# Row-tiled attention scores with a compact masked query, a separate buffer for the expert phase, and a later split between the two attention phases

A Trainium2 kernel in raw Bass, reviewed for correctness before it was run.

## The reference

~~~python
import numpy as np
import jax
import jax.numpy as jnp
def _softmax(x, axis=-1):
    return jax.nn.softmax(x, axis=axis)
def _gelu(x):
    return jax.nn.gelu(x, approximate=True)
def _silu(x):
    return jax.nn.silu(x)
def _sigmoid(x):
    return jax.nn.sigmoid(x)
def _layernorm(x, axis=-1, eps=1e-05):
    m = jnp.mean(x, axis=axis, keepdims=True)
    v = jnp.var(x, axis=axis, keepdims=True)
    return (x - m) / jnp.sqrt(v + eps)
def _scatter_add(tgt, idx, src, axis=0):
    return tgt.at[idx].add(src)
def _segment_sum(src, seg, n):
    return jax.ops.segment_sum(src, seg, n)
kernel_name = 'mk_prb_d1_jaxref_r4_7ad9c8'
def setup_inputs(seed: int=0):
    np.random.seed(seed)
    _w = jnp.asarray
    def _L0_attn_setup():
        import jax, jax.numpy as jnp
        import numpy as np
        D_MODEL = 256
        N_HEADS = 16
        HEAD_DIM = D_MODEL // N_HEADS
        WINDOW = 128
        LOCAL_BLOCK = 64
        LATENT_TOKENS = 64
        LATENT_D = 64
        LATENT_HEADS = 4
        LATENT_HD = LATENT_D // LATENT_HEADS
        NEG = -1000000000.0
        def _local_attention(q, k, v):
            B, H, S, hd = q.shape
            bs = min(S, max(WINDOW, LOCAL_BLOCK))
            nb = S // bs
            w = WINDOW
            L = bs + w - 1
            k_pad = jnp.pad(k, ((0, 0), (0, 0), (w - 1, 0), (0, 0)))
            v_pad = jnp.pad(v, ((0, 0), (0, 0), (w - 1, 0), (0, 0)))
            starts = jnp.arange(nb) * bs
            idx = starts[:, None] + jnp.arange(L)[None, :]
            kb = k_pad[:, :, idx]
            vb = v_pad[:, :, idx]
            qb = q.reshape(B, H, nb, bs, hd)
            q_pos = starts[:, None] + jnp.arange(bs)[None, :]
            k_gpos = starts[:, None] + jnp.arange(L)[None, :] - (w - 1)
            dist = q_pos[:, :, None] - k_gpos[:, None, :]
            allowed = (dist > 0) & (dist <= w) & (k_gpos[:, None, :] >= 0)
            scale = 1.0 / np.sqrt(hd)
            scores = jnp.einsum('bhnqd,bhnkd->bhnqk', qb, kb) * scale
            scores = jnp.where(allowed, scores, NEG)
            attn = jax.nn.softmax(scores, axis=-1)
            attn = jnp.where(allowed.any(-1)[None, None, :, :, None], attn, 0.0)
            out = jnp.einsum('bhnqk,bhnkd->bhnqd', attn, vb)
            return out.reshape(B, H, S, hd)
        key = jax.random.key(seed)
        ks = jax.random.split(key, 14)
        B, S = (2, 1024)
        s = 0.02
        f32 = jnp.float32
        return {'x': jax.random.normal(ks[0], (B, S, D_MODEL), f32), 'qkv_w': jax.random.normal(ks[1], (D_MODEL, 3 * D_MODEL), f32) * s, 'qkv_b': jnp.zeros((3 * D_MODEL,), f32), 'rq_w': jax.random.normal(ks[2], (D_MODEL, LATENT_D), f32) * s, 'rq_b': jnp.zeros((LATENT_D,), f32), 'rkv_w': jax.random.normal(ks[3], (D_MODEL, 2 * LATENT_D), f32) * s, 'rkv_b': jnp.zeros((2 * LATENT_D,), f32), 'rout_w': jax.random.normal(ks[4], (LATENT_D, D_MODEL), f32) * s, 'rout_b': jnp.zeros((D_MODEL,), f32), 'out_w': jax.random.normal(ks[5], (D_MODEL, D_MODEL), f32) * s, 'out_b': jnp.zeros((D_MODEL,), f32), 'gl_w': jax.random.normal(ks[6], (HEAD_DIM, 1), f32) * s, 'gr_w': jax.random.normal(ks[7], (HEAD_DIM, 1), f32) * s}
    _L0_attn_in = _L0_attn_setup()
    def _L0_ffn_setup():
        import jax, jax.numpy as jnp
        import numpy as np
        B, S, H = (2, 512, 256)
        E, F, K = (64, 128, 8)
        G, TG = (8, 4)
        SCALE = 2.5
        F_SH = 128
        def _gate(x, gate_w, gate_bias):
            scores = jax.nn.sigmoid(x @ gate_w.T)
            sc = scores + gate_bias[None, :]
            T = x.shape[0]
            group_scores = jax.lax.top_k(sc.reshape(T, G, E // G), 2)[0].sum(-1)
            _, gidx = jax.lax.top_k(group_scores, TG)
            gmask = jnp.zeros((T, G), sc.dtype).at[jnp.arange(T)[:, None], gidx].set(1.0)
            smask = jnp.repeat(gmask, E // G, axis=1)
            masked = jnp.where(smask > 0, sc, -jnp.inf)
            _, tidx = jax.lax.top_k(masked, K)
            tw = jnp.take_along_axis(scores, tidx, axis=1)
            tw = tw / (tw.sum(-1, keepdims=True) + 1e-20)
            return (tidx, tw * SCALE)
        key = jax.random.key(seed)
        ks = jax.random.split(key, 9)
        def w(k, shape, fan_in):
            return jax.random.normal(k, shape, jnp.float32) / np.float32(np.sqrt(fan_in))
        return {'hidden_states': jax.random.normal(ks[0], (B, S, H), jnp.float32), 'gate_w': w(ks[1], (E, H), H), 'gate_bias': jax.random.normal(ks[2], (E,), jnp.float32) * 0.01, 'We_gate': w(ks[3], (E, H, F), H), 'We_up': w(ks[4], (E, H, F), H), 'We_down': w(ks[5], (E, F, H), F), 'Ws_gate': w(ks[6], (H, F_SH), H), 'Ws_up': w(ks[7], (H, F_SH), H), 'Ws_down': w(ks[8], (F_SH, H), F_SH)}
    _L0_ffn_in = _L0_ffn_setup()
    _d = {'L0_attn_x': _L0_attn_in['x'], 'L0_attn_qkv_w': _L0_attn_in['qkv_w'], 'L0_attn_qkv_b': _L0_attn_in['qkv_b'], 'L0_attn_rq_w': _L0_attn_in['rq_w'], 'L0_attn_rq_b': _L0_attn_in['rq_b'], 'L0_attn_rkv_w': _L0_attn_in['rkv_w'], 'L0_attn_rkv_b': _L0_attn_in['rkv_b'], 'L0_attn_rout_w': _L0_attn_in['rout_w'], 'L0_attn_rout_b': _L0_attn_in['rout_b'], 'L0_attn_out_w': _L0_attn_in['out_w'], 'L0_attn_out_b': _L0_attn_in['out_b'], 'L0_attn_gl_w': _L0_attn_in['gl_w'], 'L0_attn_gr_w': _L0_attn_in['gr_w'], 'L0_ffn_gate_w': _L0_ffn_in['gate_w'], 'L0_ffn_gate_bias': _L0_ffn_in['gate_bias'], 'L0_ffn_We_gate': _L0_ffn_in['We_gate'], 'L0_ffn_We_up': _L0_ffn_in['We_up'], 'L0_ffn_We_down': _L0_ffn_in['We_down'], 'L0_ffn_Ws_gate': _L0_ffn_in['Ws_gate'], 'L0_ffn_Ws_up': _L0_ffn_in['Ws_up'], 'L0_ffn_Ws_down': _L0_ffn_in['Ws_down']}
    _x0 = _d['L0_attn_x']
    _d['L0_attn_x'] = jax.random.normal(jax.random.fold_in(jax.random.key(seed), 1), (4, 1024, 256), dtype=_x0.dtype)
    del _x0
    return _d
def reference(L0_attn_x, L0_attn_qkv_w, L0_attn_qkv_b, L0_attn_rq_w, L0_attn_rq_b, L0_attn_rkv_w, L0_attn_rkv_b, L0_attn_rout_w, L0_attn_rout_b, L0_attn_out_w, L0_attn_out_b, L0_attn_gl_w, L0_attn_gr_w, L0_ffn_gate_w, L0_ffn_gate_bias, L0_ffn_We_gate, L0_ffn_We_up, L0_ffn_We_down, L0_ffn_Ws_gate, L0_ffn_Ws_up, L0_ffn_Ws_down):
    def _L0_attn_ref(x, qkv_w, qkv_b, rq_w, rq_b, rkv_w, rkv_b, rout_w, rout_b, out_w, out_b, gl_w, gr_w):
        import jax, jax.numpy as jnp
        import numpy as np
        D_MODEL = 256
        N_HEADS = 16
        HEAD_DIM = D_MODEL // N_HEADS
        WINDOW = 128
        LOCAL_BLOCK = 64
        LATENT_TOKENS = 64
        LATENT_D = 64
        LATENT_HEADS = 4
        LATENT_HD = LATENT_D // LATENT_HEADS
        NEG = -1000000000.0
        def _local_attention(q, k, v):
            B, H, S, hd = q.shape
            bs = min(S, max(WINDOW, LOCAL_BLOCK))
            nb = S // bs
            w = WINDOW
            L = bs + w - 1
            k_pad = jnp.pad(k, ((0, 0), (0, 0), (w - 1, 0), (0, 0)))
            v_pad = jnp.pad(v, ((0, 0), (0, 0), (w - 1, 0), (0, 0)))
            starts = jnp.arange(nb) * bs
            idx = starts[:, None] + jnp.arange(L)[None, :]
            kb = k_pad[:, :, idx]
            vb = v_pad[:, :, idx]
            qb = q.reshape(B, H, nb, bs, hd)
            q_pos = starts[:, None] + jnp.arange(bs)[None, :]
            k_gpos = starts[:, None] + jnp.arange(L)[None, :] - (w - 1)
            dist = q_pos[:, :, None] - k_gpos[:, None, :]
            allowed = (dist > 0) & (dist <= w) & (k_gpos[:, None, :] >= 0)
            scale = 1.0 / np.sqrt(hd)
            scores = jnp.einsum('bhnqd,bhnkd->bhnqk', qb, kb) * scale
            scores = jnp.where(allowed, scores, NEG)
            attn = jax.nn.softmax(scores, axis=-1)
            attn = jnp.where(allowed.any(-1)[None, None, :, :, None], attn, 0.0)
            out = jnp.einsum('bhnqk,bhnkd->bhnqd', attn, vb)
            return out.reshape(B, H, S, hd)
        B, S, D = x.shape
        qkv = x @ qkv_w + qkv_b
        q, k, v = jnp.split(qkv, 3, axis=-1)
        def heads(t):
            return t.reshape(B, S, N_HEADS, HEAD_DIM).transpose(0, 2, 1, 3)
        local = _local_attention(heads(q), heads(k), heads(v))
        chunk = -(-S // min(LATENT_TOKENS, S))
        nlat = S // chunk
        pooled = x.reshape(B, nlat, chunk, D).mean(axis=2)
        chunk_ids = jnp.arange(S) // chunk
        rq = (x @ rq_w + rq_b).reshape(B, S, LATENT_HEADS, LATENT_HD).transpose(0, 2, 1, 3)
        rkv = pooled @ rkv_w + rkv_b
        rk, rv = jnp.split(rkv, 2, axis=-1)
        rk = rk.reshape(B, nlat, LATENT_HEADS, LATENT_HD).transpose(0, 2, 1, 3)
        rv = rv.reshape(B, nlat, LATENT_HEADS, LATENT_HD).transpose(0, 2, 1, 3)
        lscale = 1.0 / np.sqrt(LATENT_HD)
        lscores = jnp.einsum('bhsd,bhld->bhsl', rq, rk) * lscale
        lat_allowed = jnp.arange(nlat)[None, :] < chunk_ids[:, None]
        lscores = jnp.where(lat_allowed[None, None], lscores, NEG)
        lattn = jax.nn.softmax(lscores, axis=-1)
        lattn = jnp.where(lat_allowed.any(-1)[None, None, :, None], lattn, 0.0)
        lat_out = jnp.einsum('bhsl,bhld->bhsd', lattn, rv)
        lat_out = lat_out.transpose(0, 2, 1, 3).reshape(B, S, LATENT_D)
        remote = lat_out @ rout_w + rout_b
        remote_h = remote.reshape(B, S, N_HEADS, HEAD_DIM).transpose(0, 2, 1, 3)
        gate = jax.nn.sigmoid(local @ gl_w + remote_h @ gr_w)
        mixed = gate * local + (1.0 - gate) * remote_h
        mixed = mixed.transpose(0, 2, 1, 3).reshape(B, S, D)
        return mixed @ out_w + out_b
    def _L0_ffn_ref(hidden_states, gate_w, gate_bias, We_gate, We_up, We_down, Ws_gate, Ws_up, Ws_down):
        import jax, jax.numpy as jnp
        import numpy as np
        B, S, H = (2, 512, 256)
        E, F, K = (64, 128, 8)
        G, TG = (8, 4)
        SCALE = 2.5
        F_SH = 128
        def _gate(x, gate_w, gate_bias):
            scores = jax.nn.sigmoid(x @ gate_w.T)
            sc = scores + gate_bias[None, :]
            T = x.shape[0]
            group_scores = jax.lax.top_k(sc.reshape(T, G, E // G), 2)[0].sum(-1)
            _, gidx = jax.lax.top_k(group_scores, TG)
            gmask = jnp.zeros((T, G), sc.dtype).at[jnp.arange(T)[:, None], gidx].set(1.0)
            smask = jnp.repeat(gmask, E // G, axis=1)
            masked = jnp.where(smask > 0, sc, -jnp.inf)
            _, tidx = jax.lax.top_k(masked, K)
            tw = jnp.take_along_axis(scores, tidx, axis=1)
            tw = tw / (tw.sum(-1, keepdims=True) + 1e-20)
            return (tidx, tw * SCALE)
        b, s, h = hidden_states.shape
        x = hidden_states.reshape(-1, h).astype(jnp.float32)
        tidx, tw = _gate(x, gate_w, gate_bias)
        T = x.shape[0]
        w_dense = jnp.zeros((T, E), tw.dtype).at[jnp.arange(T)[:, None], tidx].add(tw)
        def body(acc, ws):
            wg, wu, wdn, cw = ws
            hmid = jax.nn.silu(x @ wg) * (x @ wu)
            return (acc + cw[:, None] * (hmid @ wdn), None)
        y, _ = jax.lax.scan(body, jnp.zeros_like(x), (We_gate, We_up, We_down, w_dense.T))
        y = y.reshape(b, s, h)
        shared = jax.nn.silu(hidden_states @ Ws_gate) * (hidden_states @ Ws_up) @ Ws_down
        return y + shared
    x = L0_attn_x
    xn = _layernorm(x, axis=-1)
    x = x + _L0_attn_ref(xn, L0_attn_qkv_w, L0_attn_qkv_b, L0_attn_rq_w, L0_attn_rq_b, L0_attn_rkv_w, L0_attn_rkv_b, L0_attn_rout_w, L0_attn_rout_b, L0_attn_out_w, L0_attn_out_b, L0_attn_gl_w, L0_attn_gr_w) + _L0_ffn_ref(xn, L0_ffn_gate_w, L0_ffn_gate_bias, L0_ffn_We_gate, L0_ffn_We_up, L0_ffn_We_down, L0_ffn_Ws_gate, L0_ffn_Ws_up, L0_ffn_Ws_down)
    return x
_drawn_inputs = setup_inputs
def setup_inputs(seed=0):
    import zlib
    import numpy as np
    out = dict(_drawn_inputs(seed))
    spreads = {'L0_attn_qkv_b': (0.0, 0.665),
     'L0_attn_rq_b': (0.0, 0.8),
     'L0_attn_rkv_b': (0.0, 0.8),
     'L0_attn_rout_b': (0.0, 0.679),
     'L0_attn_out_b': (0.0, 0.1)}
    factors = {'L0_attn_qkv_w': 8.0,
     'L0_attn_rq_w': 8.0,
     'L0_attn_rkv_w': 8.0,
     'L0_attn_rout_w': 8.0,
     'L0_attn_out_w': 2.966,
     'L0_attn_gl_w': 8.0,
     'L0_attn_gr_w': 8.0}
    for name, (base, spread) in spreads.items():
        noise = np.random.default_rng([zlib.crc32(name.encode()), seed]).standard_normal(out[name].shape)
        drawn = base * np.exp(spread * noise) if base else spread * noise
        out[name] = jnp.asarray(drawn.astype(out[name].dtype))
    for name, factor in factors.items():
        out[name] = (out[name] * factor).astype(out[name].dtype)
    return out
~~~

## The kernel before

This version passed the check below.

Parts that the change does not touch are left out, as marked.

~~~python
from contextlib import ExitStack
import concourse.bass as bass
import concourse.mybir as mybir
from concourse.alu_op_type import AluOpType as ALU
ACT = mybir.ActivationFunctionType
AX_X = mybir.AxisListType.X
F32 = mybir.dt.float32
I32 = mybir.dt.int32
U32 = mybir.dt.uint32
BF16 = mybir.dt.bfloat16
P = 128
B, S, D = 4, 1024, 256
T = B * S
NB = T // P
BPS = S // P
DC = D // P
H, HD = 16, 16
HPC = P // HD
NPAIR = H // 2
LD, LH = 64, 4
LHD = LD // LH
VA = HD + 2
UQ = P // 2
WIN = P + UQ
PV = 4 * VA
NLAT = 64
CH = S // NLAT
LPB = P // CH
PPC = NPAIR // DC
E, F, K = 64, 128, 8
G, TG = 8, 4
EPG = E // G
SCALE = 2.5
TILES = (T * K + E * (P - 1)) // P // 4 * 4 + 4
SLOTS = TILES * P
PAIRS = TILES // 2
PE_ROUND = 8
XS, YS = 4, 4
ROW = 272
META = K + 1
HOME = T * K + 2 * YS * P
NX = 4
XN = 8
PER = NB // NX
FIRST = 18
OWN_ROWS, PAST_ROWS = 3, 2
MIX = 5
QT = -(-TILES // P)
RING = 8
WE = 3 * D
ROWS = 4
ROUND = 2.0 ** 23
MANY = 9
ZROWS = 2
TROWS = 8
TBLK = P // TROWS
EPD = P // TBLK
SCATTER_HALVES = 30
FILL = 3e38
EPS = 1e-5
NEG = -1e30
FLOOR = -1e20
TINY = 1e-30
def build(nc, A, out):
    with ExitStack() as ctx:
        def sb(name, shape, dt=F32):
            return ctx.enter_context(nc.sbuf_tensor(name, shape, dt))
        def ps(name, shape):
            return ctx.enter_context(nc.psum_tensor(name, shape, F32))
        def sem(name):
            return ctx.enter_context(nc.semaphore(name))
        x_all = sb("x_all", [P, NB, D])
        xT_all = sb("xT_all", [P, NB, DC, P])
        wqk = sb("wqk", [P, DC, 2 * D])
        wv = sb("wv", [P, DC, H, HD + 1])
        wrq = sb("wrq", [P, DC, 2 * LD])
        wrkv = sb("wrkv", [P, DC, 2 * LD])
        wout = sb("wout", [P, DC, D])
        wrout = sb("wrout", [P, D + H])
        wsg = sb("wsg", [P, DC, F])
        wsu = sb("wsu", [P, DC, F])
        wsd = sb("wsd", [F, D])
        gateT = sb("gateT", [P, DC, E])
        bqk = sb("bqk", [P, 2 * DC])
        bv = sb("bv", [P, H, HD + 1])
        brq = sb("brq", [P, 1])
        brk = sb("brk", [P, 1])
        brv = sb("brv", [P, LD])
        bout = sb("bout", [P, D])
        gl = sb("gl", [P, HD])
        gr = sb("gr", [P, HD])
        ident = sb("ident", [P, P])
        own_head = sb("own_head", [P, HPC])
        rk_head = sb("rk_head", [P, LH])
        masks = sb("masks", [P, 2, 2 * WIN])
        lat_wide = sb("lat_wide", [P, NLAT - LPB + NLAT])
        eps = sb("eps", [P, 1])
        stats = sb("stats", [P, NB, 6])
        mean = sb("mean", [P, NB])
        mdif = sb("mdif", [P, NB])
        var = sb("var", [P, NB])
        std = sb("std", [P, NB])
        rstd = sb("rstd", [P, NB])
        shared_mem = sb("shared_mem", [P, 5 * NB * E])
        table = lambda n: shared_mem[:, n * NB * E:(n + 1) * NB * E].rearrange("p (t e) -> p t e", t=NB)
        ra_t, rb_t, scores_t, sc_t = (table(n) for n in (0, 1, 3, 4))
        assert RING * WE <= 3 * NB * E
        ring_gu = shared_mem[:, 0:RING * 2 * D].rearrange("p (r c n) -> p r c n", r=RING, c=DC)
        ring_d = shared_mem[:, RING * 2 * D:RING * WE].rearrange("p (r n) -> p r n", r=RING)
# ... lines 110 to 116 left out
        slot8 = meta[:, :, 0:K]
        row_at = sb("row_at", [P, YS, 2])
        own_slot = sb("own_slot", [P, 2, 2])
        nth_slot = sb("nth_slot", [P, K])
        row_nth = sb("row_nth", [P, 2])
        row_idx = sb("row_idx", [P, YS, 2], U32)
        nth_parts = sb("nth_parts", [P, 2, K])
        slot_idx = sb("slot_idx", [P, NB, K], U32)
# ... lines 125 to 127 left out
        lat_rows = table(2).rearrange("p t e -> p (t e)")[:, 4 * P:8 * P]
        tail_zeros = shared_mem[:, 3 * NB * E - TROWS * ROW:3 * NB * E]
        tail_at = sb("tail_at", [P, EPD])
        tail_own = sb("tail_own", [P, EPD])
        tail_idx = sb("tail_idx", [P, E // EPD], U32)
        total_row = sb("total_row", [1, 1], I32)
        sel_b = sb("sel_b", [P, NB, E], BF16)
        per_e = sb("per_e", [P, 6, E])
        tile_no_i = sb("tile_no_i", [P, QT], I32)
        tile_no = sb("tile_no", [P, QT])
        tile_e = sb("tile_e", [P, QT])
        tile_ei = sb("tile_ei", [P, QT], I32)
        expert_row = sb("expert_row", [1, QT * P], I32)
        pair_row = sb("pair_row", [1, QT * P // 2], I32)
        ends_row = sb("ends_row", [1, E], I32)
        x_out_st = sb("x_out_st", [P, 2, ROW])
        idx_st = sb("idx_st", [P, ROWS, K], U32)
        xTs = sb("xTs", [P, DC, P])
        qT = sb("qT", [P, DC, P])
        qz = sb("qz", [P, DC, 2, HPC, UQ])
        kT = sb("kT", [P, DC, 2 * P])
        va = sb("va", [P, 2, H, VA])
        v_mid = sb("v_mid", [P, NPAIR, PV])
        oa = sb("oa", [P, H, VA])
        rqT = sb("rqT", [P, P])
        pick = sb("pick", [P, 2 * P - 1], BF16)
        count = sb("count", [P, E], BF16)
        chunk_of = sb("chunk_of", [P, 3 * NLAT])
        brkz = sb("brkz", [P, LH])
        rkz = sb("rkz", [P, LH, B, NLAT])
        rv = sb("rv", [P, B, LH, LHD + 1])
        sm_mem = sb("sm", [P, 8 * D])
        nmax = sb("nmax", [P, 4, 2])
        pr_mem = sb("pr", [P, 8 * D])
        prT_mem = sb("prT", [P, 8 * P])
        sm, pr = (m[:, 0:8 * WIN].rearrange("p (a b t) -> p a b t", a=4, b=2) for m in (sm_mem, pr_mem))
        mask = pr_mem[:, 8 * WIN:10 * WIN]
        prT = prT_mem[:, 0:6 * P].rearrange("p (j a t) -> p j a t", j=2, a=3)
        lsm, lneg = (small[:, n, :].rearrange("p (h n) -> p h n", h=LH) for n in range(2))
# ... lines 167 to 174 left out
        remote_z = sb("remote_z", [P, D + H])
        remote = remote_z[:, 0:D].rearrange("p (h d) -> p h d", h=H)
        den1 = sb("den1", [P, H])
        met = sb("met", [1, 4])
        rec = sb("rec", [P, H])
        zl = sb("zl", [P, H])
        z = sb("z", [P, H])
        tz = sb("tz", [P, H])
        dif = sb("dif", [P, H, HD])
        gate_rows = dif[0:E].rearrange("p h d -> p (h d)")
        rc_t = sm_mem[:].rearrange("p (t e) -> p t e", e=E)
        tile_cmp = sm_mem[:, 0:QT * E].rearrange("p (q e) -> p q e", e=E)
        wv_in = pr_mem[:, 0:2 * D].rearrange("p (c n) -> p c n", c=DC)
        bv_in = pr_mem[:, 2 * D:3 * D]
        gate_mul = pr_mem[:, 3 * D:5 * D]
        more_mem = qz[:].rearrange("p c u h t -> p (c u h t)")
        xs = [m.rearrange("p (a d) -> p a d", a=2) for m in
              [pr_mem[:, n * 2 * ROW:(n + 1) * 2 * ROW] for n in range(XS - 1)] + [more_mem[:, 0:2 * ROW]]]
        ys = [m.rearrange("p (a d) -> p a d", a=2) for m in
              [sm_mem[:, n * 2 * D:(n + 1) * 2 * D] for n in range(2)] +
              [more_mem[:, 4 * D + n * 2 * D:4 * D + (n + 1) * 2 * D] for n in range(2)]]
        xsT = sm_mem[:, 4 * D:8 * D].rearrange("p (j a c t) -> p j a c t", j=2, a=2, c=DC)
        sgT, hT = (prT_mem[:, n * 4 * P:(n + 1) * 4 * P].rearrange("p (j a t) -> p j a t", j=2, a=2)
                   for n in range(2))
        wt = [sb(f"wt{n}", [P, 2, DC, 2 * F]) for n in range(2)]
        zeros = wt[1][:].rearrange("p a c n -> p (a c n)")
        xn_st = sm_mem[:].rearrange("p (j d) -> p j d", j=XN)
        mixedT = sb("mixedT", [P, DC, P])
        tg = sb("tg", [F, P])
        sg = sb("sg", [F, P])
        hs = sb("hs", [F, P])
        first_row = tg
        hsT = sb("hsT", [F, P])
        psQ = ps("psQ", [P, 512])
        psV = ps("psV", [P, 512])
        psS = ps("psS", [P, 2, 512])
        psT = ps("psT", [P, 2, 512])
        psM = ps("psM", [P, 512])
        psO = ps("psO", [P, 512])
        turn_banks = (psT[:, 0, :], psT[:, 1, :], psM[:], psO[:])
        rank_banks = (psS[:, 0, :], psS[:, 1, :], psT[:, 0, :], psT[:, 1, :])
        logit_banks = (psS[:, 0, :], psS[:, 1, :], psQ[:], psV[:])
        x_in = [sem(f"x_in{n}") for n in range(NX)]
        w_in = sem("w_in")
# ... lines 219 to 335 left out
        slot_rows = nc.dram_tensor("slot_rows", (SLOTS + E * P, ROW), F32, kind="Internal").ap()
        home_rows = nc.dram_tensor("home_rows", (HOME, D), F32, kind="Internal").ap()
        xn_tiles = nc.dram_tensor("xn_tiles", (NB, P, D), F32, kind="Internal").ap()
# ... lines 339 to 344 left out
        W_ALL = 16 * 20
        block = ctx.enter_context(nc.Block())
        @block.sync
        def _(sp):
# ... lines 349 to 404 left out
            def clear_unused(n):
                rows_of = slot_rows[bass.ds(total * P + n * (P * ZROWS), P * ZROWS), :]
                sp.dma_start(rows_of.rearrange("(p r) d -> p (r d)", r=ZROWS), zeros[:, 0:ZROWS * ROW]).then_inc(cleared, 16)
            for e in range(RING):
                for j in range(2):
# ... lines 410 to 438 left out
            for j in range(2):
                announce(j, (E - RING) // 2 - 1)
            sp.wait_ge(pairs_done, PAIRS + 1)
            for j in range(YS):
                sp.wait_ge(y_out[j], 32 * (PAIRS // YS))
            def load_past(t):
                sp.dma_start(rows_in[:, t % PAST_ROWS, :, :], home[t]).then_inc(rows_ready[t % PAST_ROWS], 16)
# ... lines 446 to 448 left out
            def announce_own(t):
                sp.wait_ge(rows_ready[PAST_ROWS + t % OWN_ROWS], 16 * ((t - FIRST) // OWN_ROWS + 1))
                sp.sem_inc(rows_landed, 1)
            def store_own(t):
# ... lines 453 to 482 left out
        def _(pool):
# ... lines 484 to 518 left out
            after(nc.gpsimd.tensor_copy(tail_at[:], slot_idx[:, 0, :].bitcast(I32)))
            words = slot_idx[:].rearrange("p t k -> p (t k)")[:, 0:NB].bitcast(I32)
            after(nc.gpsimd.iota(words, pattern=[[K * P, NB]], base=-HOME, channel_multiplier=K))
            after(nc.gpsimd.tensor_copy(meta[:, :, K], words))
            after(nc.gpsimd.iota(words[:, 0:K], pattern=[[1, K]], base=0, channel_multiplier=0))
            after(nc.gpsimd.tensor_copy(nth_slot[:], words[:, 0:K]))
            for n in range(2 * YS):
                after(nc.gpsimd.tensor_scalar(row_at[:, n // 2, n % 2:n % 2 + 1], tile_no[:, 0:1], float(K * T + n * P), None, ALU.add))
            for a in range(2):
                after(nc.gpsimd.tensor_scalar(own_slot[:, 0, a:a + 1], tile_no[:, 0:1], float(a * P + 1), None, ALU.add))
            after(nc.gpsimd.memset(x_out_st[:], 0.0))
            after(nc.gpsimd.memset(tail_own[:], 1.0))
            fill(tail_own[:], 0.0, [([[-TBLK, EPD]], 0, 1, ALU.is_ge), ([[TBLK, EPD]], TBLK - 1, -1, ALU.is_ge)])
            after(nc.gpsimd.memset(own_head[:], HD ** -0.5))
            fill(own_head[:], 0.0, [([[-HD, HPC]], 0, 1, ALU.is_ge), ([[HD, HPC]], HD - 1, -1, ALU.is_ge)])
            after(nc.gpsimd.memset(rk_head[:], LHD ** -0.5))
            fill(rk_head[:], 0.0, [([[-LHD, LH]], 0, 1, ALU.is_ge), ([[LHD, LH]], LHD - 1, -1, ALU.is_ge)])
            units = lambda x: x.rearrange("p (u t) -> p u t", u=2)
            second = gate_mul[:, 0:2 * WIN]
            for rows_of, shift in ((masks[:, 1, :], 0), (second, UQ)):
                after(nc.gpsimd.memset(rows_of, 0.0))
                fill(units(rows_of), NEG, [([[0, 2], [1, WIN]], shift, -1, ALU.is_ge), ([[0, 2], [-1, WIN]], P - 1 - shift, 1, ALU.is_ge)])
                fill(units(rows_of)[:, 0, :], NEG, [([[1, WIN]], -1 - shift, 1, ALU.is_ge)])
            after(nc.gpsimd.tensor_copy(masks[UQ:P, 1, :], second[UQ:P, :]))
            after(nc.gpsimd.tensor_copy(masks[:, 0, :], masks[:, 1, :]))
            after(nc.gpsimd.memset(units(masks[:, 0, :])[:, 0, 0:P], NEG))
            after(nc.gpsimd.memset(units(masks[:, 0, :])[:, 1, 0:UQ], NEG))
            after(nc.gpsimd.memset(lat_wide[:], 0.0))
            fill(lat_wide[:], NEG, [([[-CH, 2 * NLAT - LPB]], CH * (NLAT - LPB) - CH, 1, ALU.is_ge)])
            after(nc.gpsimd.memset(va[:], 0.0))
            after(nc.gpsimd.memset(va[:, :, :, VA - 1:VA], 1.0))
            after(nc.gpsimd.memset(v_mid[:], 0.0))
            after(nc.gpsimd.memset(kT[:], 0.0))
            after(nc.gpsimd.memset(rv[:], 0.0))
            for par in range(2):
# ... lines 554 to 558 left out
            def gate_column(dst, src, g, n):
                by_head = lambda x: x.rearrange("p (h d) -> p h d", d=HD)
                prod = by_head(gate_mul[:, 0:n * HD])
                after(nc.gpsimd.tensor_tensor(prod, by_head(src), g[:].unsqueeze(1).broadcast_to([P, n, HD]), ALU.mult))
                half = HD // 2
                while half > 1:
# ... lines 565 to 627 left out
            def send_home(j, u):
                pool.wait_ge(y_kept, u + 1)
                pool.sem_inc(blocks_begun, 1)
                for a in range(2):
                    pool.indirect_dma_start(home_rows, bass.IndirectOffsetOnAxis(ap=row_idx[:, j, a:a + 1], axis=0),
                                            ys[j][:, a, :], None).then_inc(y_out[j], 16)
            with pool.Fori(0, PAIRS // YS) as g:
                for j in range(YS):
# ... lines 636 to 645 left out
            pool.wait_ge(weights_kept, 1)
            pool.wait_ge(acc_done, FIRST)
            with pool.Fori(0, FIRST // PAST_ROWS) as g:
                for j in range(PAST_ROWS):
                    combine_past(j, g * PAST_ROWS + j, g)
        @block.tensor
        def _(pe):
# ... lines 653 to 718 left out
            pe.wait_ge(count_kept, 1)
            mm(psV[:, 0:E], ones[:], count[:], start=True, stop=True).then_inc(totals_ready, 1)
            for i in range(1, NB):
                mm(rank_banks[i // PER][:, i % PER * E:(i % PER + 1) * E], before[:, i:i + 1].broadcast_to([P, P]), count[:],
# ... lines 723 to 750 left out
            def shared(i):
                pe.wait_ge(q_staged, DC * (i + 1))
                pe.wait_ge(k_kept, DC * (i + 1))
                for n, w in enumerate((wsg, wsu)):
                    for c in range(DC):
                        last = mm(psQ[:, n * P:(n + 1) * P], w[:, c, :], xTs[:, c, :], start=(c == 0), stop=(c == DC - 1))
                last.then_inc(sh_ready, 1)
            def turn_mixed(i, live):
# ... lines 759 to 766 left out
                                               mixed.rearrange("p h d -> p (h d)")[:, c * P:(c + 1) * P], ident[:])
                last.then_inc(mixed_turned, 1)
            def out_project(i):
                pe.wait_ge(mixedT_ready, i + 1)
                pe.wait_ge(hs_kept, i + 1)
                for c in range(DC):
                    mm(psV[:, D:2 * D], mixedT[:, c, :], wout[:, c, :], start=(c == 0), stop=False)
                mm(psV[:, D:2 * D], hsT[:], wsd[:], start=False, stop=True).then_inc(out_ready, 1)
            def scores(i, p, nth):
                n = i * NPAIR + p
                c = p // PPC
                if p % PPC == 0:
                    pe.wait_ge(q_kept, DC * i + c + 1)
                    pe.wait_ge(k_kept, DC * i + c + 1)
                if p >= 2 or nth:
                    pe.wait_ge(masked, 2 * (n - 1))
                heads = slice(p % PPC * 2, p % PPC * 2 + 2)
                for u in range(2):
                    last = mm(psS[:, p % 2, u * WIN:(u + 1) * WIN], qz[:, c, u, heads, :].rearrange("p h t -> p (h t)"),
                              kT[:, c, u * UQ:u * UQ + WIN], start=True, stop=True)
                last.then_inc(s_ready, 1)
            def out_of(p):
                return (psO[:], psT[:, 1, :])[p // PPC][:, p % PPC * PV:(p % PPC + 1) * PV]
            def turn_probs(i, p, nth):
                n = i * NPAIR + p
                pe.wait_ge(probs, 2 * n + 2)
                if p >= 1 or nth:
                    pe.wait_ge(prT_ready, n)
                flat = pr[:, p % 4, :, :].rearrange("p u t -> p (u t)")
                for a in range(3):
                    last = nc.tensor.transpose(psT[:, 0, a * P:(a + 1) * P], flat[:, a * P:(a + 1) * P], ident[:])
                last.then_inc(probs_turned, 1)
            def values(i, p, nth):
                n = i * NPAIR + p
                pe.wait_ge(prT_ready, n + 1)
                if p % PPC == 0:
                    pe.wait_ge(v_mid_kept, DC * i + p // PPC + 1)
                    if nth:
                        pe.wait_ge(o_kept, DC * (i - 1) + p // PPC + 1)
                dst = out_of(p)
                v_of = lambda slot: va[:, slot, 2 * p:2 * p + 2, :].rearrange("p h d -> p (h d)")
                mm(dst, prT[:, p % 2, 1, :], v_mid[:, p, :], start=True, stop=False)
                mm(dst[:, 0:2 * VA], prT[:, p % 2, 0, :], v_of(0), start=False, stop=False)
                mm(dst[:, 2 * VA:PV], prT[:, p % 2, 2, :], v_of(1), start=False, stop=True).then_inc(pv_pair, 1)
            def latent_scores(i, nth):
                pe.wait_ge(rq_kept, i + 1)
                if nth:
                    pe.wait_ge(remote_kept, i)
                mm(psM[:, 0:LH * NLAT], rqT[:], rkz[:, :, batch(i), :].rearrange("p h b n -> p h (b n)"), start=True, stop=True).then_inc(lat_s, 1)
            def latent_turn(i):
                pe.wait_ge(lat_p, i + 1)
# ... lines 818 to 820 left out
                last.then_inc(lat_turned, 1)
            def latent_values(i):
                pe.wait_ge(lprT_ready, i + 1)
                for n in range(LH // 2):
                    last = mm(psM[:, 2 * n * (LHD + 1):2 * (n + 1) * (LHD + 1)], lprT[:, n, :],
                              rv[:, batch(i), 2 * n:2 * n + 2, :].rearrange("p b h d -> p (b h d)"), start=True, stop=True)
                last.then_inc(lat_o, 1)
            def latent_out_turn(i):
                pe.wait_ge(lat_kept, i + 1)
                nc.tensor.transpose(psM[:, 0:P], lat[:], ident[:]).then_inc(lat_oT, 1)
            def latent_project(i):
                pe.wait_ge(latT_ready, i + 1)
                mm(psM[:, D - H:2 * D], latT[:], wrout[:], start=True, stop=True).then_inc(remote_ready, 1)
            def body(i, nth, live=True, tail=True, last_tail=True, ahead=True):
                for s in range(NPAIR):
                    if live:
                        scores(i, s, nth)
                    if s < 2 and tail:
                        turn_probs(i - 1, s + NPAIR - 2, nth - 1)
                    if s >= 2 and live:
                        turn_probs(i, s - 2, nth)
                    if s == 7 and live:
                        latent_turn(i)
                    if s == 0 and tail:
                        latent_out_turn(i - 1)
                    if s == 0 and tail and last_tail:
                        out_project(i - 2)
                    if s == 1 and live:
                        project_v(i, nth)
                    if s == 1 and tail:
                        latent_project(i - 1)
# ... lines 852 to 938 left out
        def _(act):
# ... lines 940 to 976 left out
            def shift_k(i, c):
                act.wait_ge(s_ready, NPAIR * (i - 1) + PPC * (c + 1))
                nc.scalar.copy(kT[:, c, 0:P], kT[:, c, P:2 * P]).then_inc(k_shifted, 1)
            def keep_qk(i, c, nth):
                act.wait_ge(qk_ready, i + 1)
                if nth:
                    act.wait_ge(q_kept, DC * (i - 1) + c + 1)
                nc.scalar.activation(qT[:, c, :], psQ[:, c * P:(c + 1) * P], ACT.Identity, bias=bqk[:, c:c + 1]).then_inc(q_staged, 1)
                act.wait_ge(consts, 1)
                if nth:
# ... lines 987 to 993 left out
            def shift_v(i, c):
                act.wait_ge(pv_pair, NPAIR * (i - 1) + PPC * (c + 1))
                heads = slice(c * HPC, (c + 1) * HPC)
                nc.scalar.copy(va[:, 0, heads, :], va[:, 1, heads, :])
                nc.scalar.copy(v_mid[UQ:P, c * PPC:(c + 1) * PPC, 2 * VA:PV],
                               va[UQ:P, 1, heads, :].rearrange("p (n b) d -> p n (b d)", b=2)).then_inc(v_shifted, 1)
            def keep_v_mid(i, c):
                act.wait_ge(v_kept, DC * i + c + 1)
                heads = slice(c * HPC, (c + 1) * HPC)
                nc.scalar.copy(v_mid[0:UQ, c * PPC:(c + 1) * PPC, 0:2 * VA],
                               va[0:UQ, 1, heads, :].rearrange("p (n b) d -> p n (b d)", b=2)).then_inc(v_mid_kept, 1)
            def keep_oa(i, c, nth):
                act.wait_ge(pv_pair, NPAIR * i + PPC * (c + 1))
                if nth:
                    act.wait_ge(mix_steps, MIX * i)
# ... lines 1009 to 1033 left out
            def exps(i, p, nth):
# ... lines 1035 to 1037 left out
                for par in range(2):
                    act.wait_ge(masked, 2 * n + par + 1)
                    nc.scalar.activation(pr[:, p % 4, par, :], sm[:, p % 4, par, :], ACT.Exp,
                                         bias=nmax[:, p % 4, par:par + 1], scale=-1.0).then_inc(probs, 1)
# ... lines 1042 to 1058 left out
            def keep_hs(i, nth):
# ... lines 1060 to 1062 left out
                nc.scalar.copy(hsT[:], hs[:]).then_inc(hs_kept, 1)
            def body(i, nth, live=True, tail=True, ahead=True):
                for s in range(NPAIR):
                    if s == 0 and live and nth:
# ... lines 1067 to 1170 left out
            attention(0, FIRST)
            act.wait_ge(masked, 2 * FIRST * NPAIR)
            act.wait_ge(pv_pair, FIRST * NPAIR)
            act.wait_ge(cleared, 16 * (E // ZROWS))
            for j in range(2):
                act.wait_ge(scattered[j], 16 * K * (NB // 2))
            experts()
            act.wait_ge(xs_turned, PAIRS)
            act.wait_ge(pairs_done, PAIRS + 1)
            attention(FIRST, NB)
        @block.vector
        def _(dve):
# ... lines 1183 to 1228 left out
            dve.wait_ge(w_in, W_ALL)
            def bcast(ap, n, at):
                return ap.unsqueeze(at).broadcast_to([*ap.shape[:at], n, *ap.shape[at:]])
            n_route = 0
# ... lines 1233 to 1280 left out
            for par in range(2):
                r = slice(par * NLAT, (par + 1) * NLAT)
                tt(rv[r, :, par::2, 0:LHD],
                   psO[r, :].rearrange("p (b w h d) -> p b w h d", b=B, w=2, h=LH)[:, :, 1, par::2, :],
                   bcast(brv[r, :].rearrange("p (h d) -> p h d", h=LH)[:, par::2, :], B, 1), ALU.add).then_inc(rk_kept, 1)
            for t in range(NB):
                last = v.match_replace(rb_t[:, t, :], top8[:, t, :], ra_t[:, t, :], -1.1 * FILL)
# ... lines 1288 to 1332 left out
            def stage_mask(i, blk, nth):
# ... lines 1334 to 1336 left out
                if nth:
                    dve.wait_ge(masked, 2 * NPAIR * i)
                v.tensor_copy(mask, masks[:, bass.ds(which, 1), :].rearrange("p a t -> p (a t)")).then_inc(masks_staged, 1)
                dve.wait_ge(masks_staged, i + 1)
# ... lines 1341 to 1343 left out
            def mix_sums(i):
# ... lines 1345 to 1348 left out
                dve.wait_ge(mix_steps, at)
                mix_step(v.tensor_tensor(zl[:], oa[:, :, HD], rec[:], ALU.mult), i, 3)
                at = mix_step(v.tensor_tensor(local, oa[:, :, 0:HD], bcast(rec[:], HD, 2), ALU.mult), i, 4)
                dve.wait_ge(mix_steps, at)
                dve.wait_ge(remote_kept, i + 1)
                v.tensor_tensor(z[:], zl[:], remote_z[:, D:D + H], ALU.add).then_inc(z_ready, 1)
                mix_step(v.tensor_tensor(dif[:], local, remote, ALU.subtract), i, 5)
            def mix(i):
                dve.wait_ge(tz_ready, i + 1)
                dve.wait_ge(mix_steps, i * MIX + 5)
                v.scalar_tensor_tensor(dif[:], bcast(tz[:], HD, 2), 1.0, dif[:], ALU.add, ALU.mult).then_inc(gdif_ready, 1)
                dve.wait_ge(gdif_ready, i + 1)
                v.scalar_tensor_tensor(mixed, dif[:], 0.5, remote, ALU.mult, ALU.add).then_inc(mixed_ready, 1)
            def keep_q(i, c, nth):
                dve.wait_ge(q_staged, DC * i + c + 1)
                if nth:
                    dve.wait_ge(s_ready, NPAIR * (i - 1) + PPC * (c + 1))
                v.tensor_tensor(qz[:, c, :, :, :], bcast(qT[:, c, :].rearrange("p (u t) -> p u t", u=2), HPC, 2),
                                bcast(bcast(own_head[:], UQ, 2), 2, 1), ALU.mult).then_inc(q_kept, 1)
            def keep_v(i, c, nth):
                dve.wait_ge(v_ready, i + 1)
                if nth:
                    dve.wait_ge(v_shifted, DC * (i - 1) + c + 1)
                heads = slice(c * HPC, (c + 1) * HPC)
                v.tensor_tensor(va[:, 1, heads, 0:HD + 1], psV[:, 0:D + H].rearrange("p (h d) -> p h d", h=H)[:, heads, :],
                                bv[:, heads, :], ALU.add).then_inc(v_kept, 1)
            def keep_rq(i, nth):
                if nth:
                    dve.wait_ge(lat_s, i)
                v.tensor_scalar(rqT[:], psV[:, D + H:D + H + P], brq[:], None, ALU.add).then_inc(rq_kept, 1)
            def latent_max(i, blk):
                seen = blk * -LPB + (BPS - 1) * LPB
                if not isinstance(seen, int):
                    seen = dve.snap(seen)
                dve.wait_ge(lat_s, i + 1)
                v.tensor_tensor(lsm, psM[:, 0:LH * NLAT].rearrange("p (h n) -> p h n", h=LH), bcast(lat_wide[:, bass.ds(seen, NLAT)], LH, 1),
                                ALU.add).then_inc(lat_steps, 1)
                dve.wait_ge(lat_steps, 4 * i + 1)
                v.tensor_reduce(lmax[:], lsm, AX_X, ALU.max).then_inc(lat_steps, 1)
                dve.wait_ge(lat_steps, 4 * i + 2)
                v.scalar_tensor_tensor(lneg, bcast(lmax[:], NLAT, 2), FLOOR, lsm, ALU.max, ALU.subtract).then_inc(lat_neg, 1)
            def latent_out(i):
                dve.wait_ge(lat_o, i + 1)
# ... lines 1392 to 1398 left out
            def keep_shared(i, nth):
# ... lines 1400 to 1404 left out
                v.scalar_tensor_tensor(hs[:], sg[:], 0.5, psQ[:, P:2 * P], ALU.mult, ALU.mult).then_inc(hs_ready, 1)
            def accumulate(i, combining):
                dve.wait_ge(out_ready, i + 1)
                if combining:
                    dve.wait_ge(combined, i - FIRST + 1)
                v.tensor_tensor(x_all[:, i, :], psV[:, D:2 * D], x_all[:, i, :], ALU.add).then_inc(acc_done, 1)
            def mask_pair(i, p, nth):
                n = i * NPAIR + p
                dve.wait_ge(s_ready, n + 1)
                if p >= 4 or nth:
                    dve.wait_ge(probs, 2 * (n - 3))
                v.memset(met[:, p % 4:p % 4 + 1], 0.0)
                for u in range(2):
                    v.tensor_tensor_reduce(sm[:, p % 4, u, :], psS[:, p % 2, u * WIN:(u + 1) * WIN],
                                           mask[:, u * WIN:(u + 1) * WIN], -1.0, -FLOOR, ALU.add, ALU.min,
                                           nmax[:, p % 4, u:u + 1]).then_inc(masked, 1)
            def body(i, blk, nth, live=True, tail=True, ahead=True, last_tail=True, combining=False, resuming=False):
                if live:
                    stage_mask(i, blk, nth)
                for s in range(NPAIR):
                    if live:
                        mask_pair(i, s, nth)
                    if s == 0 and tail and last_tail:
                        accumulate(i - 2, combining)
                    if s == 1 and live:
                        if resuming:
                            for j in range(2, YS):
                                dve.wait_ge(y_out[j], 32 * (PAIRS // YS))
                        keep_q(i, 1, nth)
                    if s == 2 and live:
                        keep_v(i, 0, nth)
                        keep_rq(i, nth)
                    if s == 3 and live:
                        keep_v(i, 1, nth)
                        keep_shared(i, nth)
                    if s == 4 and tail:
                        mix_sums(i - 1)
                    if s == 5 and live:
                        latent_max(i, blk)
                    if s == 6 and tail:
                        mix(i - 1)
                    if s == 6 and live and ahead:
                        keep_q(i + 1, 0, 2 if nth else 1)
                    if s == 7 and live:
                        latent_out(i)
                    if combining and live and resuming and s >= NPAIR - K // 2:
                        for k in range(2):
                            add_row(i, 2 * (s - NPAIR) + K + k)
                    if combining and live and not resuming:
                        add_row(i, s)
            def add_row(t, k):
                n = t - FIRST
                if k == 0:
                    dve.wait_ge(rows_landed, n + 1)
                else:
                    dve.wait_ge(combine_steps, (K - 1) * n + k)
                row = rows_in[:, bass.ds(PAST_ROWS + t % OWN_ROWS, 1), k, :].rearrange("p a d -> p (a d)")
                ins = v.scalar_tensor_tensor(x_all[:, t, :], row, w8[:, t, k:k + 1], x_all[:, t, :], ALU.mult, ALU.add)
                ins.then_inc(combine_steps if k < K - 1 else combined, 1)
            def attention(start, end, combining):
                nth = min(start, 2)
                if combining:
                    for j in range(2):
                        dve.wait_ge(y_out[j], 32 * (PAIRS // YS))
                keep_q(start, 0, nth)
                if combining:
                    dve.wait_ge(gu_ready, PAIRS)
                body(start, start % BPS, nth, tail=False, combining=combining, resuming=combining)
                body(start + 1, start % BPS + 1, max(nth, 1), last_tail=False, combining=combining)
                with dve.Fori(start + 2, end - 1) as i:
                    body(i, i % BPS, 2, combining=combining)
                body(end - 1, (end - 1) % BPS, 2, ahead=False, combining=combining)
                body(end, None, 2, live=False, combining=combining)
                accumulate(end - 1, combining)
            def make_h(j, u, first):
                dve.wait_ge(silu_ready, u + 1)
                if not first:
                    dve.wait_ge(pairs_done, u)
                v.tensor_tensor(hT[:, j % 2, :, :], psS[:, j % 2, :].rearrange("p (a n) -> p a n", a=2)[:, :, P:2 * P],
                                sgT[:, j % 2, :, :], ALU.mult).then_inc(h_ready, 1)
            def keep_y(j, u, turn):
                dve.wait_ge(pairs_done, u + 2)
                if not (isinstance(turn, int) and turn == 0):
                    dve.wait_ge(y_out[j], 32 * turn)
                v.tensor_copy(ys[j].rearrange("p a d -> p (a d)"), (psM, psO)[j % 2][:]).then_inc(y_kept, 1)
            def keep_meta(j, u, turn):
# ... lines 1491 to 1494 left out
                if not (isinstance(turn, int) and turn == 0):
                    dve.wait_ge(y_out[j], 32 * turn)
                for a in range(2):
                    last = v.scalar_tensor_tensor(nth_parts[:, a, :], xs[j][:, a, D:D + K], own_slot[:, j % 2, a:a + 1], nth_slot[:],
# ... lines 1499 to 1530 left out
            attention(0, FIRST, False)
            dve.wait_ge(probs, 2 * FIRST * NPAIR)
            dve.wait_ge(pv_pair, FIRST * NPAIR)
            experts()
            then(v.tensor_reduce(wsum[:], w8[:], AX_X, ALU.add))
            then(ts(wsum[:], wsum[:], 1e-20, None, ALU.add))
            then(v.reciprocal(wsum[:], wsum[:]))
            then(ts(wsum[:], wsum[:], SCALE, None, ALU.mult))
            tt(w8[:], w8[:], bcast(wsum[:], K, 2), ALU.mult).then_inc(weights_kept, 1)
            dve.wait_ge(weights_kept, 1)
            attention(FIRST, NB, True)
_INS = ['L0_attn_x', 'L0_attn_qkv_w', 'L0_attn_qkv_b', 'L0_attn_rq_w', 'L0_attn_rq_b', 'L0_attn_rkv_w', 'L0_attn_rkv_b',
# ... lines 1543 to 1545 left out
def kernel(**inputs):
# ... lines 1547 to 1551 left out
    for name in _INS:
        arrays[f"in_{name}"] = np.ascontiguousarray(inputs[name])
        aps[name] = nc.dram_tensor(f"in_{name}", arrays[f"in_{name}"].shape, F32, kind="ExternalInput").ap()
    out = nc.dram_tensor("out", (B, S, D), F32, kind="ExternalOutput").ap()
# ... lines 1556 to 1559 left out
~~~

## The change

The score matmuls used all 128 contraction rows against a query that was zero outside one head. The new version contracts only the 32 rows of a head pair and issues two pairs from different row groups into the two `psS` banks, so that they can overlap in the array. The masked query then needs two copies instead of eight, so `keep_q` writes a quarter as much and `qz` shrinks. The expert buffers that lived inside `qz` move to `more_mem`, the waits at the resume point are dropped, and `FIRST` moves from 18 to 20 blocks.

~~~diff
--- before.py
+++ after.py
@@ -41,9 +41,9 @@
 HOME = T * K + 2 * YS * P
 NX = 4
 XN = 8
 PER = NB // NX
-FIRST = 18
+FIRST = 20
 OWN_ROWS, PAST_ROWS = 3, 2
 MIX = 5
 QT = -(-TILES // P)
 RING = 8
@@ -90,8 +90,9 @@
         gl = sb("gl", [P, HD])
         gr = sb("gr", [P, HD])
         ident = sb("ident", [P, P])
         own_head = sb("own_head", [P, HPC])
+        own_half = sb("own_half", [P, 2])
         rk_head = sb("rk_head", [P, LH])
         masks = sb("masks", [P, 2, 2 * WIN])
         lat_wide = sb("lat_wide", [P, NLAT - LPB + NLAT])
         eps = sb("eps", [P, 1])
@@ -143,9 +144,9 @@
         x_out_st = sb("x_out_st", [P, 2, ROW])
         idx_st = sb("idx_st", [P, ROWS, K], U32)
         xTs = sb("xTs", [P, DC, P])
         qT = sb("qT", [P, DC, P])
-        qz = sb("qz", [P, DC, 2, HPC, UQ])
+        qz = sb("qz", [P, DC, 2, 2, UQ])
         kT = sb("kT", [P, DC, 2 * P])
         va = sb("va", [P, 2, H, VA])
         v_mid = sb("v_mid", [P, NPAIR, PV])
         oa = sb("oa", [P, H, VA])
@@ -186,14 +187,14 @@
         tile_cmp = sm_mem[:, 0:QT * E].rearrange("p (q e) -> p q e", e=E)
         wv_in = pr_mem[:, 0:2 * D].rearrange("p (c n) -> p c n", c=DC)
         bv_in = pr_mem[:, 2 * D:3 * D]
         gate_mul = pr_mem[:, 3 * D:5 * D]
-        more_mem = qz[:].rearrange("p c u h t -> p (c u h t)")
+        more_mem = sb("more_mem", [P, 2 * ROW + 4 * D])
         xs = [m.rearrange("p (a d) -> p a d", a=2) for m in
               [pr_mem[:, n * 2 * ROW:(n + 1) * 2 * ROW] for n in range(XS - 1)] + [more_mem[:, 0:2 * ROW]]]
         ys = [m.rearrange("p (a d) -> p a d", a=2) for m in
               [sm_mem[:, n * 2 * D:(n + 1) * 2 * D] for n in range(2)] +
-              [more_mem[:, 4 * D + n * 2 * D:4 * D + (n + 1) * 2 * D] for n in range(2)]]
+              [more_mem[:, 2 * ROW + n * 2 * D:2 * ROW + (n + 1) * 2 * D] for n in range(2)]]
         xsT = sm_mem[:, 4 * D:8 * D].rearrange("p (j a c t) -> p j a c t", j=2, a=2, c=DC)
         sgT, hT = (prT_mem[:, n * 4 * P:(n + 1) * 4 * P].rearrange("p (j a t) -> p j a t", j=2, a=2)
                    for n in range(2))
         wt = [sb(f"wt{n}", [P, 2, DC, 2 * F]) for n in range(2)]
@@ -530,8 +531,10 @@
             after(nc.gpsimd.memset(tail_own[:], 1.0))
             fill(tail_own[:], 0.0, [([[-TBLK, EPD]], 0, 1, ALU.is_ge), ([[TBLK, EPD]], TBLK - 1, -1, ALU.is_ge)])
             after(nc.gpsimd.memset(own_head[:], HD ** -0.5))
             fill(own_head[:], 0.0, [([[-HD, HPC]], 0, 1, ALU.is_ge), ([[HD, HPC]], HD - 1, -1, ALU.is_ge)])
+            after(nc.gpsimd.tensor_tensor(own_head[:, 0:4], own_head[:, 0:4], own_head[:, 4:8], ALU.add))
+            after(nc.gpsimd.tensor_tensor(own_half[:], own_head[:, 0:2], own_head[:, 2:4], ALU.add))
             after(nc.gpsimd.memset(rk_head[:], LHD ** -0.5))
             fill(rk_head[:], 0.0, [([[-LHD, LH]], 0, 1, ALU.is_ge), ([[LHD, LH]], LHD - 1, -1, ALU.is_ge)])
             units = lambda x: x.rearrange("p (u t) -> p u t", u=2)
             second = gate_mul[:, 0:2 * WIN]
@@ -778,14 +781,16 @@
                 if p % PPC == 0:
                     pe.wait_ge(q_kept, DC * i + c + 1)
                     pe.wait_ge(k_kept, DC * i + c + 1)
                 if p >= 2 or nth:
-                    pe.wait_ge(masked, 2 * (n - 1))
-                heads = slice(p % PPC * 2, p % PPC * 2 + 2)
+                    pe.wait_ge(masked, 2 * n)
                 for u in range(2):
-                    last = mm(psS[:, p % 2, u * WIN:(u + 1) * WIN], qz[:, c, u, heads, :].rearrange("p h t -> p (h t)"),
-                              kT[:, c, u * UQ:u * UQ + WIN], start=True, stop=True)
-                last.then_inc(s_ready, 1)
+                    for m in (p, p + 1):
+                        r = slice(m % PPC * 2 * HD, (m % PPC + 1) * 2 * HD)
+                        last = mm(psS[:, m % 2, u * WIN:(u + 1) * WIN], qz[r, c, u, :, :].rearrange("p h t -> p (h t)"),
+                                  kT[r, c, u * UQ:u * UQ + WIN], start=True, stop=True)
+                        if u == 1:
+                            last.then_inc(s_ready, 1)
             def out_of(p):
                 return (psO[:], psT[:, 1, :])[p // PPC][:, p % PPC * PV:(p % PPC + 1) * PV]
             def turn_probs(i, p, nth):
                 n = i * NPAIR + p
@@ -832,9 +837,9 @@
                 pe.wait_ge(latT_ready, i + 1)
                 mm(psM[:, D - H:2 * D], latT[:], wrout[:], start=True, stop=True).then_inc(remote_ready, 1)
             def body(i, nth, live=True, tail=True, last_tail=True, ahead=True):
                 for s in range(NPAIR):
-                    if live:
+                    if live and s % 2 == 0:
                         scores(i, s, nth)
                     if s < 2 and tail:
                         turn_probs(i - 1, s + NPAIR - 2, nth - 1)
                     if s >= 2 and live:
@@ -1362,10 +1367,10 @@
             def keep_q(i, c, nth):
                 dve.wait_ge(q_staged, DC * i + c + 1)
                 if nth:
                     dve.wait_ge(s_ready, NPAIR * (i - 1) + PPC * (c + 1))
-                v.tensor_tensor(qz[:, c, :, :, :], bcast(qT[:, c, :].rearrange("p (u t) -> p u t", u=2), HPC, 2),
-                                bcast(bcast(own_head[:], UQ, 2), 2, 1), ALU.mult).then_inc(q_kept, 1)
+                v.tensor_tensor(qz[:, c, :, :, :], bcast(qT[:, c, :].rearrange("p (u t) -> p u t", u=2), 2, 2),
+                                bcast(bcast(own_half[:], UQ, 2), 2, 1), ALU.mult).then_inc(q_kept, 1)
             def keep_v(i, c, nth):
                 dve.wait_ge(v_ready, i + 1)
                 if nth:
                     dve.wait_ge(v_shifted, DC * (i - 1) + c + 1)
@@ -1421,16 +1426,14 @@
             def body(i, blk, nth, live=True, tail=True, ahead=True, last_tail=True, combining=False, resuming=False):
                 if live:
                     stage_mask(i, blk, nth)
                 for s in range(NPAIR):
-                    if live:
+                    if live and s % 2 == 0:
                         mask_pair(i, s, nth)
+                        mask_pair(i, s + 1, nth)
                     if s == 0 and tail and last_tail:
                         accumulate(i - 2, combining)
                     if s == 1 and live:
-                        if resuming:
-                            for j in range(2, YS):
-                                dve.wait_ge(y_out[j], 32 * (PAIRS // YS))
                         keep_q(i, 1, nth)
                     if s == 2 and live:
                         keep_v(i, 0, nth)
                         keep_rq(i, nth)
@@ -1462,11 +1465,8 @@
                 ins = v.scalar_tensor_tensor(x_all[:, t, :], row, w8[:, t, k:k + 1], x_all[:, t, :], ALU.mult, ALU.add)
                 ins.then_inc(combine_steps if k < K - 1 else combined, 1)
             def attention(start, end, combining):
                 nth = min(start, 2)
-                if combining:
-                    for j in range(2):
-                        dve.wait_ge(y_out[j], 32 * (PAIRS // YS))
                 keep_q(start, 0, nth)
                 if combining:
                     dve.wait_ge(gu_ready, PAIRS)
                 body(start, start % BPS, nth, tail=False, combining=combining, resuming=combining)
~~~

## The check

The check is the build for the chip, then a run in the instruction-level simulator with its race detector on. The run must end, and the outputs must be finite and agree with the reference within bounds. The ways it can end:

A. it passes
B. a data race: two accesses to the same memory (SBUF, PSUM or DRAM) that nothing orders, a PSUM bank conflict among them
C. a semaphore race: a wait that different increments can meet, or an increment or clear that is not ordered with a wait and can change what the wait sees
D. deadlock or hang: instructions wait on each other for ever, whether the build finds the cycle, the simulator stops, or the run times out
E. NaN or inf turns up in an output or on the way
F. wrong values: finite, but they differ from the reference by more than the check allows
G. a read of memory that was never written or still holds another tile's data, or an access out of bounds
H. the build refuses the kernel: no space, an operand or instruction that the hardware rules do not allow, or a check of the builder such as low-precision accumulation
I. the chip stops the program with an error

## The review, before the run

**Resume after the experts (least trust).** The change removes two groups of waits on `y_out`.

- The group `for j in range(2, YS)` stood before `keep_q(i, 1, nth)`. It protected `ys[2]` and `ys[3]`, which shared memory with `qz[:, 1]`. With `more_mem` separate, that removal is right.
- The group `for j in range(2)` in `attention` is a different case. `ys[0]` and `ys[1]` are still `sm_mem[:, n * 2 * D:(n + 1) * 2 * D]`, columns 0 to 1023. The new `more_mem` does not touch them.

The attention scratch `sm` is the same memory. Pair slot 0 is columns 0–383, slot 1 is 384–767 and slot 2 is 768–1151. The first `mask_pair` calls of block `FIRST` therefore overwrite `ys[0]` and `ys[1]`.

The readers are the indirect DMAs in `send_home`, which increment `y_out[j]`. The last turn is u = 156 and 157, and `y_out[j] >= 32 * 40` proves those reads finished. `keep_y` and `keep_meta` wait at most for `32 * turn` = 32·39, the turn before.

What still precedes the first `mask_pair`:
- `gu_ready` covers PE reads of `xsT`.
- `q_staged`, `q_kept` and `s_ready` come from ACT, DVE and PE. ACT's visible gates are `xs_turned` and `pairs_done`.
- `probs` refers to blocks before the experts.

None of these follows the last output DMAs. SP does wait for every `y_out`, but DVE sees that only through `rows_landed` in `add_row`. In the resuming body that runs from s = 4, after pairs 0–5 are written. The DMAs may well have ended by then in time, but nothing orders them. The shown code has no other wait that could, and hidden code at the end of `experts()` is the only escape.

**`psS` banks.** `scores` now fills both banks, so it needs pairs through n−1 read. `masked >= 2 * n` is exactly that at two increments per pair. Consecutive matmuls alternate banks, and both writes of one bank use one row group. The Trainium skill, "PSUM — Partial Sum Buffer", forbids different row tiles in one bank at once. The next pair's row group reaches that bank only after `masked`. Safe.

**`s_ready`.** It rises once per pair, on the u = 1 matmul, in order m = p then p+1. Eight per block, as `keep_q` and `shift_k` expect. Safe.

**Deadlock.** `mask_pair(i, s + 1)` now waits for `probs` 2(n−2), with n the even pair. PE's `turn_probs` in step s−1 already required that before `scores(i, s)`. The `masked` wait is met by DVE's step s−2. No new cycle.

**`own_half`.** Adding columns 4–7 onto 0–3, then 2–3 onto 0–1, leaves even heads in column 0 and odd heads in column 1. Within a 32-row group this selects the pair's two heads. The scale stays `HD ** -0.5`. Values are right if no hidden line reads the folded `own_head`.

**Shapes.** Stationary [32, 128], moving [32, 192], output 128×192, and two outputs fill 384 of 512 columns. Row starts are 0, 32, 64, 96. The Trainium skill, "TensorE: Matmul & The Clock Gate", lists all four as valid tile positions. A builder check on start 96 remains a small risk.

**Space.** `qz` falls from 2048 to 512 floats, `more_mem` adds 1568 and `own_half` 2. That is 34 floats more per partition, in an SBUF already near 200 KiB. Probably fits.

**`FIRST = 20`.** It divides by `PAST_ROWS`. `start % BPS` is 4, so the next block is 5. `announce_own` and `add_row` use `t % OWN_ROWS`, and `(t - FIRST) // OWN_ROWS + 1` still counts visits per slot: t = 20 and 23 share slot 2 with counts 1 and 2. Safe.

**Uninitialised reads, numerics.** `xs[3]`, `ys[2]` and `ys[3]` are written before use, as before. Dropping zero products leaves the scores the same.

Chances: A 16%, B 65%, C 1%, D 3%, E 1%, F 2%, G 1%, H 10%, I 1%.

Forecast: B.

## The result

The version failed with a data race.

~~~text
RaceCondition: Single-core race (core 0)
WRITE(sm) without proper synchronization with prior op READ(sm) that updates y_out0 to 1264, but this WRITE only waited on y_out0 >= 1248. The prior op is SDMA packets on SWDGE queue 0 (qPoolDynamic) engines 0,1,2,3,4,5,6,7,8,9,10,11,12,13,14,15 (#576 on engine 0).
Prior Instruction I-1692 :  PL DMACopy out=[dt.float32@home_rows_set:[[256, 33792], [1, 256]]] in=[dt.float32@sm_set:[[2048, 128], [1, 256]], dt.uint32@row_idx_set:[[8, 128], [1, 1]], R[Pool_last_index_1690]] queue=qPoolDynamic mode=Copy oob_is_err=True cce_op=AluOpType.bypass single_packet=False ant_dge_precooked=False  update:S[y_out0]+=16
Current Instruction I-8291 : DVE TENSOR_TENSOR_REDUCE_ADD_MIN out=[dt.float32@sm_set:[[2048, 128], [1, 192]], dt.float32@nmax_set:[[8, 128], [1, 1]]] in=[dt.float32@psS_set:[[1024, 128], [1, 192]], dt.float32@pr_set+1536:[[2048, 128], [1, 192]], 100000000000000000000, -1] isa_opcode=174 verify=True op_name=TENSOR_TENSOR_REDUCE_ADD_MIN rd1_en=True subdim=0 shape=CustomDveShape.TTSS imm2=0.0 row=1 perf_max=0 stateful=False 
~~~

## The repair

A later version passed the same check. Against the failing version:

~~~diff
--- before.py
+++ after.py
@@ -1460,18 +1460,21 @@
                 if k == 0:
                     dve.wait_ge(rows_landed, n + 1)
                 else:
                     dve.wait_ge(combine_steps, (K - 1) * n + k)
                 row = rows_in[:, bass.ds(PAST_ROWS + t % OWN_ROWS, 1), k, :].rearrange("p a d -> p (a d)")
                 ins = v.scalar_tensor_tensor(x_all[:, t, :], row, w8[:, t, k:k + 1], x_all[:, t, :], ALU.mult, ALU.add)
                 ins.then_inc(combine_steps if k < K - 1 else combined, 1)
             def attention(start, end, combining):
                 nth = min(start, 2)
+                if combining:
+                    for j in range(2):
+                        dve.wait_ge(y_out[j], 32 * (PAIRS // YS))
                 keep_q(start, 0, nth)
                 if combining:
                     dve.wait_ge(gu_ready, PAIRS)
                 body(start, start % BPS, nth, tail=False, combining=combining, resuming=combining)
                 body(start + 1, start % BPS + 1, max(nth, 1), last_tail=False, combining=combining)
                 with dve.Fori(start + 2, end - 1) as i:
                     body(i, i % BPS, 2, combining=combining)
                 body(end - 1, (end - 1) % BPS, 2, ahead=False, combining=combining)
                 body(end, None, 2, live=False, combining=combining)
~~~

## Why

**The memory.** `ys[0]` and `ys[1]` are built from `sm_mem[:, n * 2 * D:(n + 1) * 2 * D]`, so they occupy columns 0–511 and 512–1023 of `sm`. The attention scratch is a view of the same tensor: `sm_mem` cut as `m[:, 0:8 * WIN]`, four pair slots of 384 columns. Slot 0 lies inside `ys[0]`, slot 1 crosses into `ys[1]`, and slot 2 covers its end. The change moved `more_mem`, and so `ys[2]` and `ys[3]`, out of `qz`. It left `ys[0]` and `ys[1]` where they were.

**The lost order.** `send_home` reads `ys[j]` by DMA, twice per turn, and each DMA ends with `.then_inc(y_out[j], 16)`. TILES comes to 320, so PAIRS is 160 and each `y_out[j]` sees 40 turns, or 32 · 40 = 1280. Inside the expert phase DVE waits for `32 * turn`, whose largest value is 32 · 39 = 1248. The deleted lines in `attention`, `for j in range(2): dve.wait_ge(y_out[j], 32 * (PAIRS // YS))`, were the waits for the last 32.

**The message.** The prior read takes 256 columns at offset 0 of `sm`, which is `ys[0][:, 0, :]`. It raises `y_out0` to 1264 = 1248 + 16, so it is the first DMA of the 40th turn. The current write is 192 columns at offset 0 of `sm`, with the mask at `pr` + 1536 = 8 · WIN. That is `mask_pair` with `p % 4 == 0` and u = 0. In the resuming body this fits p = 0 and p = 4, and p = 0 comes first in code order. DVE had waited only for 1248.

The later path through SP, which waits for every `y_out[j]`, reaches DVE as `rows_landed` in `add_row`. In the resuming body `add_row` begins at s = 4, after `mask_pair` for pairs 0–5. That is too late.

**The repair.** It puts back exactly those three lines, before `keep_q(start, 0, nth)`. DVE then waits until `y_out[0]` and `y_out[1]` reach 1280, their full totals, before any write to `sm` in the second attention phase. This is a real cure: the full total shows that both DMAs of the last turn have finished with their source.

The repair leaves everything else in place: the row-tiled `scores`, `own_half`, the new `masked` wait, `FIRST = 20`, the separate `more_mem`, and the absence of the waits for j = 2 and 3. That version passed, so none of these causes a failure in this check. It also bears out, for this check, that the `range(2, YS)` waits were no longer needed once `ys[2]` and `ys[3]` had their own memory.

**Not settled.** The checker reports one pair of accesses. By the column arithmetic `ys[1]` was exposed in the same way, but no report names it. The output values of the failing version are not shown; for the reported pair the message names the read as the prior op.

## On a chip

It could do harm: if DVE's masked scores reach `sm` before the last DMA has read `ys[0]`, those scores go to `home_rows` and, where the rows of that turn belong to tokens, are later added as expert output, with no error raised. That the full count on the completion semaphore shows such a DMA is finished rests on the Trainium skill, "DMA: Bandwidth & Descriptors". Whether the last turn holds token rows (`HOME` leaves room past `T * K`, and `TILES` is an upper bound), and whether the timing would actually let the write win, is not shown.

## The review in hindsight

The review named the cause and chose the right letter. The deciding step was to split the removed waits by the memory each one guarded instead of judging them as one group. For j = 2 and 3 it followed the move to `more_mem` and found the removal sound, which the repaired run bears out. For j = 0 and 1 it went back to the definition of `ys`, saw that `ys[0]` and `ys[1]` "are still" slices of `sm_mem`, and laid them beside the column ranges of the pair slots.

It then worked out the strongest wait that remained, 32·39 against 32·40, and the tool printed the same 1248. It also closed the most likely escape, the path from SP through `rows_landed`, by counting that `add_row` in the resuming body starts only at s = 4.

The places it called safe (bank alternation, `s_ready` counts, `FIRST`) stayed in the version that passed, as did `own_half`, which it called right on a condition about hidden lines. So did the operand shapes and the added SBUF, where it had kept a 10% chance of a refused build.

## What to carry to other kernels

When a buffer is moved to its own memory and waits are deleted as a result, list every buffer those waits covered and check that each one really moved. A semaphore array indexed by j can guard different memory for different j. For a DMA source that is reused after a loop, compare the last wait inside the loop with the full total: a wait on the previous turn does not by itself order the last turn's DMAs. A later wait on another engine helps only if its signal reaches the writer before the first write.
